# A change to a kernel

A Trainium2 kernel in raw Bass. Each change is traced through the code before it is run; then its result is given, and at the end why.

## The inputs

From the reference program:

~~~python
kernel_name = 'mk_seq_postln_d1_jaxref_r4_79ec0b'
_drawn_inputs = setup_inputs
def setup_inputs(seed: int=0):
    np.random.seed(seed)
    _w = jnp.asarray
    def _L0_attn_setup():
        import jax, jax.numpy as jnp
        import numpy as np
        H = 16
        DK = 128
        DV = 128
        M = 64
        EPS = 1e-05
        CLAMP = 32.0
        ROPE_BASE = 10000.0
        def _rope(x, cos, sin):
            x1, x2 = jnp.split(x, 2, axis=-1)
            return jnp.concatenate([x1 * cos - x2 * sin, x2 * cos + x1 * sin], axis=-1)
        key = jax.random.key(seed)
        ks = jax.random.split(key, 9)
        B, T, D = (1, 512, 512)
        sc = 0.02
        return {'hidden_states': jax.random.normal(ks[0], (B, T, D), jnp.float32), 'Wq': jax.random.normal(ks[1], (H * DK, D), jnp.float32) * sc, 'Wk': jax.random.normal(ks[2], (H * DK, D), jnp.float32) * sc, 'Wv': jax.random.normal(ks[3], (H * DV, D), jnp.float32) * sc, 'Wg': jax.random.normal(ks[4], (H * DV, D), jnp.float32) * sc, 'Wo': jax.random.normal(ks[5], (D, H * DV), jnp.float32) * sc, 'Ws1': jax.random.normal(ks[6], (16, D), jnp.float32) * sc, 'Ws2': jax.random.normal(ks[7], (H * M, 16), jnp.float32) * sc, 'bs2': jnp.zeros((H * M,), jnp.float32), 'g_norm_weight': jnp.ones((DV,), jnp.float32)}
    _L0_attn_in = _L0_attn_setup()
    def _L0_ffn_setup():
        import jax, jax.numpy as jnp
        import numpy as np
        key = jax.random.key(seed)
        k1, k2, k3, k4 = jax.random.split(key, 4)
        B, S, D_IN, D_OUT = (4, 1024, 512, 512)
        x = jax.random.normal(k1, (B, S, D_IN), dtype=jnp.float32)
        weight = jax.random.normal(k2, (D_OUT, D_IN), dtype=jnp.float32) * 0.02
        scale_weight = jax.random.uniform(k3, (D_OUT,), dtype=jnp.float32, minval=0.5, maxval=1.5)
        bias = jax.random.normal(k4, (D_OUT,), dtype=jnp.float32) * 0.02
        return {'x': x, 'weight': weight, 'scale_weight': scale_weight, 'bias': bias}
    _L0_ffn_in = _L0_ffn_setup()
    _d = {'L0_attn_hidden_states': _L0_attn_in['hidden_states'], 'L0_attn_Wq': _L0_attn_in['Wq'], 'L0_attn_Wk': _L0_attn_in['Wk'], 'L0_attn_Wv': _L0_attn_in['Wv'], 'L0_attn_Wg': _L0_attn_in['Wg'], 'L0_attn_Wo': _L0_attn_in['Wo'], 'L0_attn_Ws1': _L0_attn_in['Ws1'], 'L0_attn_Ws2': _L0_attn_in['Ws2'], 'L0_attn_bs2': _L0_attn_in['bs2'], 'L0_attn_g_norm_weight': _L0_attn_in['g_norm_weight'], 'L0_ffn_weight': _L0_ffn_in['weight'], 'L0_ffn_scale_weight': _L0_ffn_in['scale_weight'], 'L0_ffn_bias': _L0_ffn_in['bias']}
    _x0 = _d['L0_attn_hidden_states']
    _d['L0_attn_hidden_states'] = jax.random.normal(jax.random.fold_in(jax.random.key(seed), 1), (4, 512, 512), dtype=_x0.dtype)
    del _x0
    return _d
def setup_inputs(seed=0):
    import zlib
    import numpy as np
    out = dict(_drawn_inputs(seed))
    spreads = {'L0_attn_bs2': (0.0, 0.8), 'L0_attn_g_norm_weight': (1.0, 0.2)}
    factors = {'L0_attn_Wq': 8.0,
     'L0_attn_Wk': 8.0,
     'L0_attn_Ws1': 8.0,
     'L0_attn_Ws2': 8.0,
     'L0_ffn_bias': 3.39}
    for name, (base, spread) in spreads.items():
        noise = np.random.default_rng([zlib.crc32(name.encode()), seed]).standard_normal(out[name].shape)
        drawn = base * np.exp(spread * noise) if base else spread * noise
        out[name] = jnp.asarray(drawn.astype(out[name].dtype))
    for name, factor in factors.items():
        out[name] = (out[name] * factor).astype(out[name].dtype)
    return out
~~~

## The kernel

This version passes the check below. Parts that the changes do not touch are left out, as marked.

~~~python
from contextlib import ExitStack
import concourse.bass as bass
from concourse import mybir
P = 128
BATCH, T, D = 4, 512, 512
HEADS, DK, DV, M = 16, 128, 128, 64
RANK = 16
HG = 4
GROUPS = HEADS // HG
CB = T // P
CHUNKS = BATCH * CB
STEPS = GROUPS * CHUNKS
KT = D // P
F = HG * DK
H = HG * M
CLAMP, EPS = 32.0, 1e-5
SCALE = DK ** -0.5
WQ, WK, WV, WG, WO = range(5)
F32 = mybir.dt.float32
F32R = mybir.dt.float32r
ALU = mybir.AluOpType
ACT = mybir.ActivationFunctionType
AX = mybir.AxisListType
SMALL = {}
# ... lines 25 to 28 left out
SMALL_COLS = SMALL["ws2"][1]
TABLE_COLS = SMALL["ws2"][0]
def gated_slot_attention_block(nc, hs_cols, hs_rows, w_groups, ws1, small_in, ffn_w, ffn_scale, ffn_bias, out):
    with ExitStack() as ctx:
        def sb(name, cols, dt=F32):
            return ctx.enter_context(nc.sbuf_tensor(name, [P, cols], dt))
        def bank(name):
            return ctx.enter_context(nc.psum_tensor(name, [P, 512], F32))
        def sem(name):
            return ctx.enter_context(nc.semaphore(name))
        x_dram = nc.dram_tensor("x_scratch", (1 + CHUNKS + STEPS, P, D), F32, kind="Internal").ap()
# ... lines 40 to 42 left out
        w_raw = [sb(f"w_raw{s}", KT * F) for s in range(2)]
        ws2_part = sb("ws2_part", HEADS * M, F32R)
        wf_hi, wf_lo = w_hi[WQ], w_lo[WQ]
        small = sb("small_ops", SMALL_COLS)
        cos_t, sin_t, cos_q, sin_q, keep, ident, gn, one_row, u_of_own, u_of_hi, w_of_own, w_of_hi, ws2_raw = [small[:, a:b] for a, b in SMALL.values()]
        ident_keep = sb("ident_keep", 2 * P, F32R)
        minus_half = sb("minus_half", HG)
        ws1_raw = sb("ws1_raw", KT * 64)
        scale_row = sb("scale_row", D)
        u_rounded, u_scaled = sb("u_rounded", P, F32R), sb("u_scaled", P)
        u_all = sb("u_all", CHUNKS * P, F32R)
        masked, o_sq, kT = [sb(n, F)[:, :] for n in ("masked", "o_sq", "kT")]
        gate = [sb(f"gate{s}", F)[:, :] for s in range(2)]
        kv = [sb(f"kv{s}", 2 * F)[:, :] for s in range(2)]
        prob, okT, s_clip = [sb(n, H)[:, :] for n in ("prob", "okT", "s_clip")]
        es = [sb(f"es{s}", H)[:, :] for s in range(2)]
        hs_raw = [sb(f"hs_raw{s}", KT * P) for s in range(2)]
        hs_hi = [sb(f"hs_hi{s}", KT * 2 * P, F32R) for s in range(2)]
        hs_lo = [sb(f"hs_lo{s}", KT * 2 * P, F32R) for s in range(2)]
# ... lines 62 to 75 left out
        part = [sb(f"part{s}", D) for s in range(2)]
        bank_qv, bank_kg, bank_t, bank_a, bank_c, bank_e = [
            bank(n) for n in ("bank_qv", "bank_kg", "bank_t", "bank_a", "bank_c", "bank_e")]
        s1_acc = bank_e[:, 0:H]
        esT_acc, cumsT_acc = [bank_e[:, :].rearrange("p (r k t) -> p r k t", r=2, k=2)[:, :, k, :] for k in range(2)]
        bank_wo = ctx.enter_context(nc.psum_tensor("bank_wo", [P, 1024], F32))
        bank_s, bank_o = bank_wo[:, 0:512], bank_wo[:, 512:1024]
        slots_acc = okT_acc = bank_wo[:, H:2 * H]
        ok_acc = bank_wo[:, 512:512 + H]
        u_acc = bank_wo[:, 512:512 + P]
        def w2_of(h):
            start = 512 * (h % 2) + P * (h // 2)
            return bank_wo[:, start:start + P]
        def o_of(h):
            start = 512 * (h % 2) + H + P * (h // 2)
            return bank_wo[:, start:start + P]
        def okT_of(h):
            rows, at = slice(64 * (h % 2), 64 * (h % 2) + 64), H + P * (h // 2)
            return bank_wo[rows, at:at + P]
        def paired(bank_half):
            return bank_wo[:, :].rearrange("p (e k r x) -> p e k r x", e=2, k=2, x=P)[:, :, bank_half, :, :]
        def by_parity(ap):
            return ap.rearrange("p (r e x) -> p e r x", e=2, x=P)
        LAST = 4
        bias_row = rope_b
        def quarters(t):
            return [t[:, D * s:D * s + D] for s in range(LAST)]
        x_row, x1, x1T_hi, x1T_lo = [quarters(t) for t in (w_raw[1], w_raw[0], w_hi[2], w_lo[2])]
        x1_bias, y_row, z = [[t[:, :] for t in four] for four in (
            (qT[0][:, 0:D], kv[0][:, 0:D], kv[1][:, 0:D], qT[0][:, D:2 * D]), (kT, kv[0][:, D:2 * D], kv[1][:, D:2 * D], o_sq), (gate[0], gate[1], masked, rope_a))]
        banks_T, banks_ffn = (bank_c, bank_e, bank_a, bank_s), (bank_qv, bank_kg, bank_t, bank_o)
        FIRST, SECOND = 0, 1
        STATS, MEAN_VAR, VAR_EPS, NEG_MEAN, RSTD, SHIFT, ROWS = range(7)
        norms = []
        for name in ("first", "second"):
            norms.append([[sb(f"{name}_{what}{s}", n) for s in range(LAST)] for what, n in
                          (("stats", 6), ("mean_var", 2), ("var_eps", 1), ("neg_mean", 1), ("rstd", 1), ("shift", 1))])
        const_in, ws1_in, ws2_in, scale_in = sem("const_in"), sem("ws1_in"), sem("ws2_in"), sem("scale_in")
        part_in = [sem(f"part_in{s}") for s in range(2)]
        first_in = [[sem(f"first_in{s}_{k}") for k in range(KT)] for s in range(2)]
        first_hi_made, first_lo_made = sem("first_hi_made"), sem("first_lo_made")
        stored = [sem(f"stored{s}") for s in range(2)]
        hs_in = [sem(f"hs_in{s}") for s in range(2)]
        w_in = [sem(f"w_in{s}") for s in range(2)]
        halves_set, consts_made, ws2_made = sem("halves_set"), sem("consts_made"), sem("ws2_made")
        u_mm, u_hi_made, u_made = sem("u_mm"), sem("u_hi_made"), sem("u_made")
        hs_hi_made, hs_lo_made = sem("hs_hi_made"), sem("hs_lo_made")
        w_hi_made, w_lo_made, wk_lo_made, wo_hi_made, wo_lo_made = [
            sem(n) for n in ("w_hi_made", "w_lo_made", "wk_lo_made", "wo_hi_made", "wo_lo_made")]
        q_mm, k_mm, v_mm, g_mm, s_mm, out_mm = [sem(n) for n in ("q_mm", "k_mm", "v_mm", "g_mm", "s_mm", "out_mm")]
        a_mm, okT_mm, w2_mm, o_mm, states_mm, sumT_mm = [
            sem(n) for n in ("a_mm", "okT_mm", "w2_mm", "o_mm", "states_mm", "sumT_mm")]
        kT_mm, pT_mm, ok_mm, oT_mm, s1_mm = [sem(n) for n in ("kT_mm", "pT_mm", "ok_mm", "oT_mm", "s1_mm")]
        s1_made = sem("s1_made")
        q_turned, q_summed, k_turned, k_summed = [sem(n) for n in ("q_turned", "q_summed", "k_turned", "k_summed")]
        kT_made, v_made, states_made, a_masked, w2_masked = [
# ... lines 132 to 137 left out
        o_squared, sq_summed, eps_scaled, var_made, rms_made, o_gated_made, o_norm_made = [
            sem(n) for n in ("o_squared", "sq_summed", "eps_scaled", "var_made", "rms_made", "o_gated_made",
                             "o_norm_made")]
# ... lines 141 to 150 left out
        LOOP_STORES = [STEPS // 2, STEPS // 2]
        def parts_of(slot, n):
            return n - 1 if slot == 0 else n
        def done(u, c, ahead=0):
            return u * CB + (c + 1 + ahead)
        def carried(u, c):
            return u * (CB - 1) + (c + 1)
        def all_steps_in_line(body):
            for u in range(GROUPS * BATCH):
                g, b = divmod(u, BATCH)
                last = b == BATCH - 1
                changes = last and g < GROUPS - 1
                for c in range(CB):
                    body(u, g, b, c, changes, CB if changes or not last else CB - 1 - c)
        SLOT = {WQ: 1, WK: 0, WV: 1, WG: 0, WO: 0}
        def wo_in(g, b):
            return g * 6 + b + 1
        def next_raw_in(m, g):
            return g * 6 + (5 if m == WK else 6) if SLOT[m] == 0 else g * 2 + (1 if m == WQ else 2)
        def first_quarter(m, k):
            return slice(F * k, F * k + F), 16 * (1 if m in (WQ, WK) else 2), KT * m + k + 1
        FFN_RAW_IN = 2 * GROUPS - 1
        def pair_of(j):
            return (j - 1) // 2 % 2, (j - 1) % 2
        def in_pair(pair, j):
            buffer, e = pair_of(j)
            return pair[buffer][:, :].rearrange("p (k e t) -> p k e t", e=2, t=P)[:, :, e, :]
        def tiles_of(ap):
            return ap.rearrange("p (k t) -> p k t", t=P)
        def hs_loaded(j):
            return 16 * ((j - 1) // 2 + 1)
        def half_of(n):
            return (n - 1) // 2, (n - 1) % 2
        def per_head(ap, n=HG):
            return ap.rearrange("p (h x) -> p h x", h=n)
        def over_heads(ap, n=HG):
            return ap.unsqueeze(1).broadcast_to([P, n, ap.shape[1]])
        def over_columns(ap, n):
            return ap.unsqueeze(2).broadcast_to([P, ap.shape[1], n])
        def last_phase(eng, lag_max, tick, begin=LAST, before=LAST, after={}):
            for t in range(begin, before):
                tick(t, t % LAST)
# ... lines 193 to 199 left out
        def staged(t, s, lag):
            return t - lag, (s - lag) % LAST, not isinstance(t, int) or 0 <= t - lag < CHUNKS
        def kv_of(slot, which):
            return kv[slot].rearrange("p (h e x) -> p h e x", e=2, x=P)[:, :, which, :]
        block = ctx.enter_context(nc.Block())
        @block.sync
        def _(sp):
            def load_hs(slot, chunk):
                sp.dma_start(hs_raw[slot][:, :], hs_cols[chunk]).then_inc(hs_in[slot], 16)
            def load_x(slot, row):
                sp.dma_start(part[slot][:, :], row).then_inc(part_in[slot], 16)
            def load_w(m, g):
                sp.dma_start(w_raw[SLOT[m]][:, :], w_groups[g, m]).then_inc(w_in[SLOT[m]], 16)
            def w_split(hi, lo):
                sp.wait_ge(w_hi_made, hi)
                sp.wait_ge(w_lo_made, lo)
            def load_first(m, k):
                cols, _, _ = first_quarter(m, k)
                sp.dma_start(w_raw[SLOT[m]][:, cols], w_groups[0, m][:, cols]).then_inc(first_in[SLOT[m]][k], 16)
            load_hs(0, 0)
            load_hs(1, 1)
# ... lines 221 to 224 left out
            sp.dma_start(small[:, 0:TABLE_COLS], small_in[:, 0:TABLE_COLS]).then_inc(const_in, 16)
            sp.dma_start(ws1_raw[:, :], ws1).then_inc(ws1_in, 16)
            for k in range(KT):
                sp.wait_ge(first_lo_made, KT * WQ + k + 1)
# ... lines 229 to 233 left out
            for slot in range(2):
                sp.wait_ge(hs_lo_made, slot + 1)
                sp.wait_ge(u_mm, slot + 1)
                load_hs(slot, slot + 2)
            sp.wait_ge(first_lo_made, KT * WG + KT)
            load_w(WO, 0)
            def load_row(j, s):
                sp.dma_start(x_row[s], x_dram[j + (1 + STEPS)]).then_inc(x_in[s], 16)
            def row_free(j):
                sp.wait_ge(norm_sems[FIRST][ROWS], j + (1 - LAST))
            def step(u, g, b, c, last, left):
                if left == CB - 1:
# ... lines 246 to 250 left out
                    for j in range(LAST):
                        load_row(j, j)
                if not left:
                    sp.wait_ge(k_summed, STEPS)
                    sp.dma_start(bias_row[:, :], ffn_bias.partition_broadcast(P)).then_inc(bias_in, 16)
                i = done(u, c)
                if i + 4 <= STEPS:
                    sp.wait_ge(hs_hi_made, i + 2)
                    sp.wait_ge(hs_lo_made, i + 2)
                    if i + 2 <= CHUNKS:
                        sp.wait_ge(u_mm, i + 2)
                    load_hs(c % 2, (i + 3) % CHUNKS)
                if c == 0 and last:
                    load_w(WQ, g + 1)
                if c == 3 and last:
                    sp.wait_ge(wk_lo_made, g + 1)
                    load_w(WG, g + 1)
                if c == 1 and left >= CB:
                    sp.wait_ge(wo_hi_made, u + 1)
                    sp.wait_ge(wo_lo_made, u + 1)
# ... lines 271 to 282 left out
                if row:
                    sp.wait_ge(part_made, row)
                    sp.dma_start(x_dram[row + CHUNKS], part[c % 2][:, :]).then_inc(stored[c % 2], 16)
                if c == 3 and last:
                    w_split(g * 4 + 4, g * 3 + 3)
# ... lines 288 to 292 left out
            sp.wait_ge(part_made, STEPS)
            sp.dma_start(x_dram[STEPS + CHUNKS], part[0][:, :]).then_inc(stored[0], 16)
            for s in range(2):
                sp.wait_ge(stored[s], 16 * LOOP_STORES[s])
# ... lines 297 to 300 left out
            for s in range(LAST):
                sp.wait_ge(z_out[s], 16 * CHUNKS // LAST)
        @block.gpsimd
        def _(pool):
            pool.memset(minus_half[:, :], -0.5).then_inc(halves_set, 1)
            def hs_split(j):
                pool.wait_ge(hs_hi_made, j)
                pool.tensor_tensor(in_pair(hs_lo, j), tiles_of(hs_raw[(j - 1) % 2][:, :]),
                                   in_pair(hs_hi, j).bitcast(F32), ALU.subtract).then_inc(hs_lo_made, 1)
            def q_sum(n):
                pair, half = half_of(n)
                pool.wait_ge(q_turned, n)
                pool.tensor_tensor(qT[pair % 2][:, F * half:F * half + F], rope_a[:, :], rope_b[:, :], ALU.add
                                   ).then_inc(q_summed, 1)
            def k_sum(slot, n):
                pool.wait_ge(k_turned, n)
                pool.tensor_tensor(kv_of(slot, 0), per_head(rope_a[:, :]), per_head(rope_b[:, :]), ALU.add).then_inc(k_summed, 1)
            def es_split(slot, n):
                pool.wait_ge(es_hi_made, n)
                pool.tensor_tensor(es_lo[slot][:, :], es[slot][:, :], es_hi[slot][:, :].bitcast(F32),
                                   ALU.subtract).then_inc(es_lo_made, 1)
# ... lines 322 to 329 left out
            def tick(t, s):
                j, slot, there = staged(t, s, 2)
                if there:
                    pool.wait_ge(norm_sems[FIRST][ROWS], j + 1)
                    pool.tensor_tensor(x1_bias[slot], x1[slot], bias_row[:, :], ALU.add).then_inc(biased_made, 1)
                for which, lag in ((FIRST, 0), (SECOND, 4)):
                    j, slot, there = staged(t, s, lag)
                    if there:
                        var_eps, rstd = norms[which][VAR_EPS][slot], norms[which][RSTD][slot]
                        pool.wait_ge(norm_sems[which][VAR_EPS], j + 1)
                        pool.tensor_tensor(rstd[:, :], var_eps[:, :], minus_half[:, 0:1], ALU.pow
                                           ).then_inc(norm_sems[which][RSTD], 1)
            def o_norm(j):
                pool.wait_ge(o_gated_made, j)
                pool.wait_ge(var_made, j)
                pool.tensor_tensor(rms[:, :], var[:, :], minus_half[:, :], ALU.pow).then_inc(rms_made, 1)
                pool.wait_ge(rms_made, j)
                pool.tensor_tensor(per_head(o_gated[:, :]), per_head(o_gated[:, :]), over_columns(rms[:, :], DV),
                                   ALU.mult).then_inc(o_norm_made, 1)
            def step(u, g, b, c, last, left):
                if done(u, c) > 1:
# ... lines 351 to 370 left out
                    tick(2, 2)
                    tick(3, 3)
            all_steps_in_line(step)
            o_norm(STEPS)
            last_phase(pool, 4, tick)
        @block.scalar
        def _(act):
            def copy(dst, src, scale=1.0):
                return act.activation(dst, src, ACT.Copy, scale=scale)
            def u_hi(n):
                act.wait_ge(u_mm, n)
                if n > 1:
                    act.wait_ge(u_made, n - 1)
                act.activation(u_rounded[:, :], u_acc, ACT.Identity, bias=one_row).then_inc(u_hi_made, 1)
                copy(u_scaled[:, :], u_acc, u_of_own).then_inc(u_hi_made, 1)
            def ws2_hi(a, b):
                copy(ws2_low[:, a:b], ws2_raw[:, a:b]).then_inc(ws2_made, 1)
                copy(ws2_raw[:, a:b], ws2_raw[:, a:b], w_of_own).then_inc(ws2_made, 1)
            def first_hi(m):
                for k in range(KT):
                    cols, loaded, _ = first_quarter(m, k)
                    act.wait_ge(first_in[SLOT[m]][k], loaded)
                    copy(w_hi[m][:, cols], w_raw[SLOT[m]][:, cols]).then_inc(first_hi_made, 1)
            def w_split(m, loads):
                act.wait_ge(w_in[SLOT[m]], 16 * loads)
                copy(w_hi[m][:, :], w_raw[SLOT[m]][:, :]).then_inc(w_hi_made, 1)
            def hs_split(j):
                act.wait_ge(hs_in[(j - 1) % 2], hs_loaded(j))
                copy(in_pair(hs_hi, j), tiles_of(hs_raw[(j - 1) % 2][:, :])).then_inc(hs_hi_made, 1)
            def exp_s(slot, n):
                act.wait_ge(s_clipped, n)
                act.activation(es[slot][:, :], s_clip[:, :], ACT.Exp).then_inc(es_made, 1)
                act.wait_ge(es_made, n)
                copy(es_hi[slot][:, :], es[slot][:, :]).then_inc(es_hi_made, 1)
            def from_bank(dst, src, wait, n, made):
                act.wait_ge(wait, n)
                copy(dst, src).then_inc(made, 1)
            def two(ap):
                return ap.rearrange("p (r t) -> p r t", r=2)
            def turned(slot, n, first):
                act.wait_ge(sumT_mm, n)
                copy(two(esT[:, :]), esT_acc).then_inc(esT_made, 1)
                if first:
                    copy(two(cumsT[slot][:, :]), cumsT_acc).then_inc(cumsT_made, 2)
                else:
                    for r in range(2):
                        act.activation(cumsT[slot][:, P * r:P * r + P], cumsT_acc[:, r, :], ACT.Identity,
                                       bias=cumsT[1 - slot][:, P * r + P - 1:P * r + P]).then_inc(cumsT_made, 1)
            for k in (1, 3):
                cols, _, _ = first_quarter(WQ, k)
                act.dma_start(w_raw[SLOT[WQ]][:, cols], w_groups[0, WQ][:, cols]).then_inc(first_in[SLOT[WQ]][k], 16)
            act.wait_ge(halves_set, 1)
            copy(sum_sq[:, :], minus_half[:, :])
# ... lines 424 to 428 left out
            u_hi(1)
            u_hi(2)
            first_hi(WV)
            copy(ident_keep[:, 0:P], ident).then_inc(consts_made, 1)
            copy(ident_keep[:, P:2 * P], keep).then_inc(consts_made, 1)
            act.wait_ge(ws2_in, 16)
            ws2_hi(0, H)
            first_hi(WG)
            exp_s(0, 1)
            hs_split(3)
            hs_split(4)
            from_bank(kv_of(0, 1), per_head(bank_qv[:, :]), v_mm, 1, v_made)
            act.wait_ge(g_mm, 1)
            act.activation(gate[0][:, :], bank_kg[:, :], ACT.Tanh, scale=0.5).then_inc(th_made, 1)
            turned(0, 1, True)
            from_bank(kT[:, :], bank_t[:, :], kT_mm, 1, kT_made)
            ws2_hi(H, GROUPS * H)
            def rows(which, j, slot, src, dst):
                neg_mean, rstd, shift = [norms[which][k][slot] for k in (NEG_MEAN, RSTD, SHIFT)]
                act.wait_ge(norm_sems[which][RSTD], j + 1)
                act.activation(shift[:, :], neg_mean[:, :], ACT.Copy, scale=rstd[:, 0:1]
                               ).then_inc(norm_sems[which][SHIFT], 1)
                act.wait_ge(norm_sems[which][SHIFT], j + 1)
                act.activation(dst, src, ACT.Identity, bias=shift[:, 0:1], scale=rstd[:, 0:1]
                               ).then_inc(norm_sems[which][ROWS], 1)
            def turned_x1(j, slot):
                act.wait_ge(x1T_mm, j + 1)
                copy(x1T_hi[slot], banks_T[slot][:, :]).then_inc(x1T_hi_made, 1)
            def tick(t, s, turn=True):
                j, slot, there = staged(t, s, 1)
                if there and turn:
                    turned_x1(j, slot)
                j, slot, there = staged(t, s, 0)
                if there:
                    rows(FIRST, j, slot, x_row[slot], x1[slot])
                j, slot, there = staged(t, s, 4)
                if there:
                    if not isinstance(j, int) or j >= LAST:
                        act.wait_ge(z_out[slot], (j - slot) * (16 // LAST))
                    rows(SECOND, j, slot, y_row[slot], z[slot])
                    act.wait_ge(norm_sems[SECOND][ROWS], j + 1)
                    act.dma_start(out[j], z[slot]).then_inc(z_out[slot], 16)
            def step(u, g, b, c, last, left):
                i, n = done(u, c), done(u, c, 1)
                if last and c == 3:
                    w_split(WV, next_raw_in(WV, g))
                if c % 2 and i + 4 <= STEPS:
                    hs_split(i + 3)
                if c:
                    from_bank(s1[:, :], s1_acc, s1_mm, carried(u, c - 1), s1_made)
                if not left:
                    tick(1, 1)
                if i > 1:
                    from_bank(oT_hi, bank_t[:, :], oT_mm, i - 1, oT_hi_made)
                if not left:
                    tick(2, 2)
                if i + 2 <= CHUNKS:
                    u_hi(i + 2)
                if last and c == 1:
                    act.wait_ge(q_mm, i + 2)
                    w_split(WQ, next_raw_in(WQ, g))
                if last and c == 3:
                    w_split(WG, next_raw_in(WG, g))
                if left == CB - 2:
                    act.wait_ge(wf_scaled_made, KT)
                    act.wait_ge(q_mm, STEPS)
                    copy(wf_hi[:, :], w_raw[1][:, :]).then_inc(wf_hi_made, 1)
                act.wait_ge(ok_shifted, i)
                act.activation(prob, prob, ACT.Exp).then_inc(prob_made, 1)
# ... lines 498 to 502 left out
                if c == 0:
                    if i > 1:
                        act.wait_ge(out_mm, i - 1)
                    act.wait_ge(w_in[0], wo_in(g, b) * 16)
                    copy(wo_hi[:, :], w_raw[0][:, :], gn).then_inc(wo_hi_made, 1)
                if left == 1:
                    tick(0, 0)
# ... lines 510 to 522 left out
            all_steps_in_line(step)
            turned_x1(3, 3)
            from_bank(oT_hi, bank_o[:, :], oT_mm, STEPS, oT_hi_made)
            tick(4, 0, turn=False)
            last_phase(act, 4, tick, begin=5, before=2 * LAST)
        @block.vector
        def _(dve):
            def minus_hi(dst, src, hi):
                return dve.tensor_tensor(dst, src, hi.bitcast(F32), ALU.subtract)
            def u_lo(n):
                dve.wait_ge(u_hi_made, 2 * n)
                dve.scalar_tensor_tensor(u_all[:, P * (n - 1):P * n], u_rounded[:, :].bitcast(F32), u_of_hi,
                                         u_scaled[:, :], ALU.mult, ALU.add).then_inc(u_made, 1)
            def ws2_lo(a, b, n):
                dve.wait_ge(ws2_made, n)
                dve.scalar_tensor_tensor(ws2_part[:, a:b], ws2_low[:, a:b].bitcast(F32), w_of_hi,
                                         ws2_raw[:, a:b], ALU.mult, ALU.add).then_inc(ws2_made, 1)
            def first_lo(m):
                for k in range(KT):
                    cols, _, quarters_made = first_quarter(m, k)
                    dve.wait_ge(first_hi_made, quarters_made)
                    minus_hi(w_lo[m][:, cols], w_raw[SLOT[m]][:, cols], w_hi[m][:, cols]).then_inc(first_lo_made, 1)
            def rotate(chunk, bank_in, turned, n):
                halves = "p (r x) -> p r x"
# ... lines 547 to 574 left out
            def w_split(m, n):
                dve.wait_ge(w_hi_made, n)
                minus_hi(w_lo[m][:, :], w_raw[SLOT[m]][:, :], w_hi[m][:, :]).then_inc(w_lo_made, 1)
            def w_split_half(m, n, half):
                dve.wait_ge(w_hi_made, n)
                cols = slice(KT * F // 2 * half, KT * F // 2 * (half + 1))
                part_made = minus_hi(w_lo[m][:, cols], w_raw[SLOT[m]][:, cols], w_hi[m][:, cols])
                if half:
                    part_made.then_inc(w_lo_made, 1)
            def lo(dst, src, hi, hi_made, n, made):
                dve.wait_ge(hi_made, n)
                minus_hi(dst, src, hi).then_inc(made, 1)
            def clip(n):
                dve.wait_ge(s_mm, n)
                dve.tensor_scalar(s_clip[:, :], slots_acc, CLAMP, -CLAMP, ALU.min, ALU.max).then_inc(s_clipped, 1)
            def make_gate(slot, n):
                dve.wait_ge(th_made, n)
                dve.scalar_tensor_tensor(gate[slot][:, :], gate[slot][:, :], 1.0, bank_kg[:, :], ALU.add, ALU.mult
                                         ).then_inc(gate_made, 1)
            def make_enz(slot, n):
                dve.wait_ge(cumsT_made, 2 * n)
                dve.reciprocal(enzT[:, :], cumsT[slot][:, :])
            def mask_a(n):
                dve.wait_ge(a_mm, n)
                dve.tensor_tensor(per_head(masked[:, :]), per_head(bank_a[:, :]), over_heads(keep), ALU.mult
                                  ).then_inc(a_masked, 1)
            def mask_w2(n):
                dve.wait_ge(w2_mm, n)
                dve.tensor_tensor(by_parity(masked[:, :]), paired(0),
                                  keep.unsqueeze(1).unsqueeze(1).broadcast_to([P, 2, 2, P]), ALU.mult
                                  ).then_inc(w2_masked, 1)
# ... lines 606 to 612 left out
            u_lo(2)
            first_lo(WV)
            ws2_lo(0, H, 2)
            rotate_k(0, 1)
            clip(1)
            first_lo(WG)
            make_enz(0, 1)
            make_gate(0, 1)
            mask_a(1)
            ws2_lo(H, GROUPS * H, 5)
            def scale_ffn():
                dve.wait_ge(w_in[1], 16 * FFN_RAW_IN)
                dve.wait_ge(scale_in, 16)
                for k in range(KT):
                    cols = slice(D * k, D * k + D)
                    dve.tensor_tensor(w_raw[1][:, cols], w_raw[1][:, cols], scale_row[:, :], ALU.mult
                                      ).then_inc(wf_scaled_made, 1)
            def split_ffn():
                dve.wait_ge(wf_hi_made, 1)
                minus_hi(wf_lo[:, :], w_raw[1][:, :], wf_hi[:, :]).then_inc(wf_lo_made, 1)
            def stats(which, slot, row):
                dve.bn_stats(norms[which][STATS][slot][:, :], row).then_inc(norm_sems[which][STATS], 1)
            def mean_var(which, slot):
                dve.bn_aggr(norms[which][MEAN_VAR][slot][:, :], norms[which][STATS][slot][:, :]
                            ).then_inc(norm_sems[which][MEAN_VAR], 1)
            def norm_factors(which, j, slot):
                moments, var_eps, neg_mean = [norms[which][k][slot] for k in (MEAN_VAR, VAR_EPS, NEG_MEAN)]
                dve.wait_ge(norm_sems[which][MEAN_VAR], j + 1)
                dve.tensor_scalar(neg_mean[:, :], moments[:, 0:1], -1.0, None, ALU.mult)
                dve.tensor_scalar(var_eps[:, :], moments[:, 1:2], EPS, None, ALU.add
                                  ).then_inc(norm_sems[which][VAR_EPS], 1)
            def tick(t, s):
                first, second, middle = [staged(t, s, lag) for lag in (0, 4, 2)]
                if first[2]:
                    j, slot, _ = first
                    dve.wait_ge(x_in[slot], (j - slot) * (16 // LAST) + 16)
                    stats(FIRST, slot, x_row[slot])
                if second[2]:
                    j, slot, _ = second
                    dve.wait_ge(ffn_mm, j + 1)
                    dve.wait_ge(biased_made, j + 1)
                    dve.tensor_tensor(y_row[slot], banks_ffn[slot][:, :], x1_bias[slot], ALU.add).then_inc(y_made, 1)
                    dve.wait_ge(y_made, j + 1)
                    stats(SECOND, slot, y_row[slot])
                if first[2]:
                    dve.wait_ge(norm_sems[FIRST][STATS], first[0] + 1)
                if second[2]:
                    dve.wait_ge(norm_sems[SECOND][STATS], second[0] + 1)
                if middle[2]:
                    j, slot, _ = middle
                    lo(x1T_lo[slot], banks_T[slot][:, :], x1T_hi[slot], x1T_hi_made, j + 1, x1T_lo_made)
                for which, (j, slot, there) in ((FIRST, first), (SECOND, second)):
                    if there:
                        mean_var(which, slot)
                for which, (j, slot, there) in ((FIRST, first), (SECOND, second)):
                    if there:
                        norm_factors(which, j, slot)
            def step(u, g, b, c, last, left):
# ... lines 671 to 673 left out
                if i + 2 <= STEPS:
                    dve.wait_ge(k_summed, i)
                    rotate_q(i + 2, bank_qv)
                dve.wait_ge(okT_mm, i)
                dve.scalar_tensor_tensor(okT, okT_acc, SCALE, enzT[:, :], ALU.mult, ALU.mult).then_inc(ok_scaled, 1)
                if i > 1:
                    lo(oT_lo, bank_t[:, :], oT_hi, oT_hi_made, i - 1, oT_lo_made)
                if not left:
                    tick(2, 2)
                if i + 2 <= CHUNKS:
                    u_lo(i + 2)
                if last and c == 3:
                    w_split_half(WV, g * 4 + 3, 1)
                dve.wait_ge(ok_mm, i)
                dve.tensor_reduce(ok_max[:, :], per_head(ok_acc), AX.X, ALU.max).then_inc(ok_maxed, 1)
                dve.wait_ge(ok_maxed, i)
                dve.tensor_tensor(per_head(prob), per_head(ok_acc), over_columns(ok_max[:, :], M), ALU.subtract
                                  ).then_inc(ok_shifted, 1)
                if left:
                    rotate_k((c + 1) % CB, n)
                    clip(n)
                dve.wait_ge(prob_made, i)
                dve.tensor_reduce(p_sum[:, :], per_head(prob), AX.X, ALU.add).then_inc(prob_summed, 1)
                dve.wait_ge(pT_mm, i)
                dve.tensor_tensor(pT[:, :], bank_t[:, 0:H], enzT[:, :], ALU.mult).then_inc(pT_made, 1)
                dve.wait_ge(prob_summed, i)
                dve.scalar_tensor_tensor(eps_sum[:, :], p_sum[:, :], 4 * EPS, p_sum[:, :], ALU.mult, ALU.mult
# ... lines 701 to 726 left out
                dve.tensor_tensor(by_parity(o_gated[:, :]), paired(1), by_parity(gate[c % 2]), ALU.mult
                                  ).then_inc(o_gated_made, 1)
                dve.tensor_reduce(sum_sq[:, :], per_head(o_sq[:, :]), AX.X, ALU.add).then_inc(sq_summed, 1)
                dve.wait_ge(sq_summed, i)
                dve.wait_ge(eps_scaled, i)
# ... lines 732 to 740 left out
            def last_oT():
                lo(oT_lo, bank_o[:, :], oT_hi, oT_hi_made, STEPS, oT_lo_made)
            def last_part():
                dve.wait_ge(out_mm, STEPS)
                dve.wait_ge(part_in[0], STEPS // 2 * 16)
                dve.tensor_tensor(part[0][:, :], bank_a[:, :], part[0][:, :], ALU.add).then_inc(part_made, 1)
# ... lines 747 to 752 left out
        def _(pe):
            def product(dst, lhs, rhs, start=True, stop=True, **kw):
                for n, (x, y) in enumerate(((lhs[0], rhs[0]), (lhs[0], rhs[1]), (lhs[1], rhs[0]))):
                    mm = pe.matmul(dst, x, y, start=start and n == 0, stop=stop and n == 2, **kw)
                return mm
            def cols(pair, a, n):
                return tuple(t[:, a:a + n] for t in pair)
            def chunk_tile(j, k):
                buffer, e = pair_of(j)
                return cols((hs_hi[buffer], hs_lo[buffer]), 2 * P * k + P * e, P)
            def project_q(n, dst, k):
                pair, half = half_of(n)
                hi, lo = cols((hs_hi[pair % 2], hs_lo[pair % 2]), 2 * P * k, 2 * P)
                for x in range(2):
                    w_cols = slice(F * k + P * (2 * half + x), F * k + P * (2 * half + x) + P)
                    out_cols = dst[:, 2 * P * x:2 * P * x + 2 * P]
                    pe.matmul(out_cols, w_hi[WQ][:, w_cols], hi, start=k == 0 and x == 0, stop=False,
                              skip_group_check=True)
                    pe.matmul(out_cols, w_hi[WQ][:, w_cols], lo, start=False, stop=False, skip_group_check=True)
                    mm = pe.matmul(out_cols, w_lo[WQ][:, w_cols], hi, start=False, stop=k == KT - 1,
                                   skip_group_check=True)
                return mm
            def project(m, dst, j):
                for k in range(KT):
                    mm = product(dst[:, :], chunk_tile(j, k),
                                 cols((w_hi[m], w_lo[m]), F * k, F), start=k == 0, stop=k == KT - 1)
                return mm
            def transposes(src, n=HG, apart=P):
                for h in range(n):
                    mm = pe.transpose(bank_t[:, P * h:P * h + P], src[:, apart * h:apart * h + P], ident)
                return mm
            def w_ready(hi, lo):
                pe.wait_ge(w_hi_made, hi)
                pe.wait_ge(w_lo_made, lo)
            def turn_and_sum(slot, n):
                pe.wait_ge(es_hi_made, n)
# ... lines 789 to 794 left out
            def s2_of(h):
                at = 2 * P * (h // 2) + P
                return states[64 * (h % 2):64 * (h % 2) + 64, at:at + P]
            def qT_of(j, h):
                buffer, e = pair_of(j)
                return qT[buffer][:, 2 * P * h + P * e:2 * P * h + P * e + P]
            def scores(n):
                pe.wait_ge(kT_made, n)
                pe.wait_ge(q_summed, 2 * ((n - 1) // 2) + 2)
                for h in range(HG):
                    mm = pe.matmul(bank_a[:, P * h:P * h + P], kT[:, P * h:P * h + P], qT_of(n, h),
                                   start=True, stop=True)
                mm.then_inc(a_mm, 1)
            def low_rank(slot):
                for k in range(KT):
                    mm = pe.matmul(u_acc[64 * (k % 2):64 * (k % 2) + 64, :], ws1_raw[:, 64 * k:64 * k + 64],
                                   hs_raw[slot][:, P * k:P * k + P], start=k < 2, stop=k >= 2, skip_group_check=True)
                mm.then_inc(u_mm, 1)
            def first_project(m, dst):
                for k in range(KT):
                    pe.wait_ge(first_lo_made, KT * m + k + 1)
                    mm = product(dst[:, :], chunk_tile(1, k), cols((w_hi[m], w_lo[m]), F * k, F),
                                 start=k == 0, stop=k == KT - 1)
                return mm
            pe.wait_ge(hs_hi_made, 2)
# ... lines 820 to 828 left out
            low_rank(0)
            pe.wait_ge(u_hi_made, 2)
            low_rank(1)
            pe.wait_ge(const_in, 16)
            pe.wait_ge(q_turned, 1)
            first_project(WV, bank_qv).then_inc(v_mm, 1)
            pe.wait_ge(ws2_made, 3)
            pe.wait_ge(u_made, 2)
            pe.matmul(slots_acc, u_all[:, 0:P], ws2_part[:, 0:H], start=True, stop=True).then_inc(s_mm, 1)
            pe.wait_ge(k_turned, 1)
            first_project(WG, bank_kg).then_inc(g_mm, 1)
# ... lines 840 to 845 left out
            def ffn(j, slot):
                pe.wait_ge(x1T_lo_made, j + 1)
                for k in range(KT):
                    mm = product(banks_ffn[slot][:, :], cols((x1T_hi[slot], x1T_lo[slot]), P * k, P),
                                 cols((wf_hi, wf_lo), D * k, D), start=k == 0, stop=k == KT - 1)
                mm.then_inc(ffn_mm, 1)
            def turn_x1(j, slot):
                pe.wait_ge(norm_sems[FIRST][ROWS], j + 1)
                for k in range(KT):
                    mm = pe.transpose(banks_T[slot][:, P * k:P * k + P], x1[slot][:, P * k:P * k + P], ident)
                mm.then_inc(x1T_mm, 1)
            def tick(t, s):
                j, slot, there = staged(t, s, 2)
                if there:
                    ffn(j, slot)
                j, slot, there = staged(t, s, 0)
                if there:
                    turn_x1(j, slot)
            def step(u, g, b, c, last, left):
# ... lines 865 to 867 left out
                if i + 2 <= STEPS:
                    pair, _ = half_of(i + 2)
                    pe.wait_ge(hs_hi_made, 2 * pair + 2)
                    pe.wait_ge(hs_lo_made, 2 * pair + 2)
                    pe.wait_ge(v_made, i)
                    if last and c == 2:
                        w_ready(g * 4 + 1, g * 3 + 1)
                    for k in range(KT):
                        mm = project_q(i + 2, bank_qv, k)
                    mm.then_inc(q_mm, 1)
                if not left:
                    pe.wait_ge(states_made, carried(u, c - 1))
                    turn_x1(0, 0)
                if c:
                    pe.wait_ge(states_made, carried(u, c - 1))
                    pe.wait_ge(cumsT_made, 2 * i)
                    for r in range(2):
                        mm = pe.transpose(s1_acc[:, P * r:P * r + P], states[:, 2 * P * r:2 * P * r + P], ident)
                    mm.then_inc(s1_mm, 1)
                pe.wait_ge(a_masked, i)
# ... lines 888 to 893 left out
                if i > 1:
                    pe.wait_ge(o_norm_made, i - 1)
                    transposes(o_gated).then_inc(oT_mm, 1)
                if c:
                    pe.wait_ge(s1_made, carried(u, c - 1))
                    for h in range(HG):
                        mm = pe.matmul(okT_of(h), s1[:, M * h:M * h + M], qT_of(i, h), start=False, stop=True,
                                       skip_group_check=True)
                    mm.then_inc(okT_mm, 1)
                if i + 2 <= CHUNKS:
                    low_rank(now)
                if not left:
                    pe.wait_ge(cumsT_made, 2 * i)
                    turn_x1(1, 1)
                if left:
                    pe.wait_ge(gate_made, i)
                    if last and c == CB - 1:
                        pe.wait_ge(wk_lo_made, g + 1)
                    project(WK, bank_kg, n).then_inc(k_mm, 1)
                pe.wait_ge(ok_scaled, i)
                if i + 2 <= CHUNKS:
                    pe.wait_ge(u_hi_made, 2 * (i + 2))
                for r in range(2):
                    mm = pe.transpose(ok_acc[:, P * r:P * r + P], okT[:, P * r:P * r + P], ident)
                mm.then_inc(ok_mm, 1)
                if not left:
                    pe.wait_ge(wf_lo_made, 1)
                    ffn(0, 0)
                if left:
                    if last and c == CB - 1:
                        pe.wait_ge(ws2_made, 6)
                    u_cols = slice(P * (i % CHUNKS), P * (i % CHUNKS) + P)
                    pe.matmul(slots_acc, u_all[:, u_cols], ws2_cols(g, last and c == CB - 1), start=True,
                              stop=True).then_inc(s_mm, 1)
                    if i + 2 <= STEPS:
                        pe.wait_ge(q_turned, i + 2)
# ... lines 930 to 987 left out
            def ws2_cols(g, next_group):
                g = g + 1 if next_group else g
                return ws2_part[:, bass.ds(g * H, H)]
# ... lines 991 to 999 left out
            def last_out():
                pe.wait_ge(oT_lo_made, STEPS)
                for h in range(HG):
                    mm = product(bank_a[:, :], cols((oT_hi, oT_lo), P * h, P), cols((wo_hi, wo_lo), D * h, D),
                                 start=h == 0, stop=h == HG - 1)
                mm.then_inc(out_mm, 1)
# ... lines 1006 to 1008 left out
def kernel(**inputs):
# ... lines 1010 to 1012 left out
    def arr(name):
        return np.ascontiguousarray(inputs[name])
    hs = arr("L0_attn_hidden_states").reshape(CHUNKS, P, D)
    hs_cols = hs.reshape(CHUNKS, P, KT, P).transpose(0, 3, 2, 1).reshape(CHUNKS, P, KT * P)
    def grouped(w):
        return w.reshape(GROUPS, F, KT, P).transpose(0, 3, 2, 1).reshape(GROUPS, P, KT * F)
# ... lines 1019 to 1066 left out
    args = [nc.dram_tensor(n, a.shape, mybir.dt.from_np(a.dtype), kind="ExternalInput").ap() for n, a in arrays.items()]
    out = nc.dram_tensor("out", (CHUNKS, P, D), F32, kind="ExternalOutput").ap()
# ... lines 1069 to 1072 left out
~~~

## The check

Each version is built for the chip and then run in the instruction-level simulator with its race detector on. The run must end, and the outputs must be finite and agree with the reference within bounds. A version can fail by a data race, a semaphore race, a deadlock, NaN or inf, wrong values, a read of memory that it has not written, or a refusal by the build. The simulator fills memory that was never written with NaN and refuses most reads of bytes that still belong to an earlier tile.

## Change 1, to the kernel above

~~~diff
--- before.py
+++ after.py
@@ -49,7 +49,8 @@
         minus_half = sb("minus_half", HG)
         ws1_raw = sb("ws1_raw", KT * 64)
         scale_row = sb("scale_row", D)
-        u_rounded, u_scaled = sb("u_rounded", P, F32R), sb("u_scaled", P)
+        ws1_split = sb("ws1_split", KT * P, F32R)
+        u_rounded, u_scaled = sb("u_rounded", 2 * P, F32R), sb("u_scaled", 2 * P)
         u_all = sb("u_all", CHUNKS * P, F32R)
         masked, o_sq, kT = [sb(n, F)[:, :] for n in ("masked", "o_sq", "kT")]
         gate = [sb(f"gate{s}", F)[:, :] for s in range(2)]
@@ -82,7 +83,7 @@
         bank_s, bank_o = bank_wo[:, 0:512], bank_wo[:, 512:1024]
         slots_acc = okT_acc = bank_wo[:, H:2 * H]
         ok_acc = bank_wo[:, 512:512 + H]
-        u_acc = bank_wo[:, 512:512 + P]
+        u_acc = bank_wo[:, 512:512 + 2 * P]
         def w2_of(h):
             start = 512 * (h % 2) + P * (h // 2)
             return bank_wo[:, start:start + P]
@@ -108,8 +109,8 @@
         STATS, MEAN_VAR, VAR_EPS, NEG_MEAN, RSTD, SHIFT, ROWS = range(7)
         norms = []
         for name in ("first", "second"):
-            norms.append([[sb(f"{name}_{what}{s}", n) for s in range(LAST)] for what, n in
-                          (("stats", 6), ("mean_var", 2), ("var_eps", 1), ("neg_mean", 1), ("rstd", 1), ("shift", 1))])
+            four = [sb(f"{name}_norm{s}", 12) for s in range(LAST)]
+            norms.append([[t[:, a:z] for t in four] for a, z in ((0, 6), (6, 8), (8, 9), (9, 10), (10, 11), (11, 12))])
         const_in, ws1_in, ws2_in, scale_in = sem("const_in"), sem("ws1_in"), sem("ws2_in"), sem("scale_in")
         part_in = [sem(f"part_in{s}") for s in range(2)]
         first_in = [[sem(f"first_in{s}_{k}") for k in range(KT)] for s in range(2)]
@@ -119,6 +120,7 @@
         w_in = [sem(f"w_in{s}") for s in range(2)]
         halves_set, consts_made, ws2_made = sem("halves_set"), sem("consts_made"), sem("ws2_made")
         u_mm, u_hi_made, u_made = sem("u_mm"), sem("u_hi_made"), sem("u_made")
+        ws1_hi_made, ws1_lo_made = sem("ws1_hi_made"), sem("ws1_lo_made")
         hs_hi_made, hs_lo_made = sem("hs_hi_made"), sem("hs_lo_made")
         w_hi_made, w_lo_made, wk_lo_made, wo_hi_made, wo_lo_made = [
             sem(n) for n in ("w_hi_made", "w_lo_made", "wk_lo_made", "wo_hi_made", "wo_lo_made")]
@@ -177,6 +179,12 @@
             return pair[buffer][:, :].rearrange("p (k e t) -> p k e t", e=2, t=P)[:, :, e, :]
         def tiles_of(ap):
             return ap.rearrange("p (k t) -> p k t", t=P)
+        def ws1_of(which):
+            return ws1_split[:, :].rearrange("p (k e x) -> p k e x", e=2, x=64)[:, :, which, :]
+        def ws1_tiles():
+            return ws1_raw[:, :].rearrange("p (k x) -> p k x", x=64)
+        def has_low_rank(i):
+            return i % 2 == 1 and i + 3 <= CHUNKS
         def hs_loaded(j):
             return 16 * ((j - 1) // 2 + 1)
         def half_of(n):
@@ -257,8 +265,6 @@
                 if i + 4 <= STEPS:
                     sp.wait_ge(hs_hi_made, i + 2)
                     sp.wait_ge(hs_lo_made, i + 2)
-                    if i + 2 <= CHUNKS:
-                        sp.wait_ge(u_mm, i + 2)
                     load_hs(c % 2, (i + 3) % CHUNKS)
                 if c == 0 and last:
                     load_w(WQ, g + 1)
@@ -377,12 +383,14 @@
         def _(act):
             def copy(dst, src, scale=1.0):
                 return act.activation(dst, src, ACT.Copy, scale=scale)
-            def u_hi(n):
+            def u_hi(n, chunks=1):
                 act.wait_ge(u_mm, n)
-                if n > 1:
-                    act.wait_ge(u_made, n - 1)
-                act.activation(u_rounded[:, :], u_acc, ACT.Identity, bias=one_row).then_inc(u_hi_made, 1)
-                copy(u_scaled[:, :], u_acc, u_of_own).then_inc(u_hi_made, 1)
+                if n > chunks:
+                    act.wait_ge(u_made, n - chunks)
+                cols = slice(0, P * chunks)
+                act.activation(u_rounded[:, cols], u_acc[:, cols], ACT.Identity, bias=one_row
+                               ).then_inc(u_hi_made, chunks)
+                copy(u_scaled[:, cols], u_acc[:, cols], u_of_own).then_inc(u_hi_made, chunks)
             def ws2_hi(a, b):
                 copy(ws2_low[:, a:b], ws2_raw[:, a:b]).then_inc(ws2_made, 1)
                 copy(ws2_raw[:, a:b], ws2_raw[:, a:b], w_of_own).then_inc(ws2_made, 1)
@@ -435,6 +443,7 @@
             ws2_hi(0, H)
             first_hi(WG)
             exp_s(0, 1)
+            copy(ws1_of(0), ws1_tiles()).then_inc(ws1_hi_made, 1)
             hs_split(3)
             hs_split(4)
             from_bank(kv_of(0, 1), per_head(bank_qv[:, :]), v_mm, 1, v_made)
@@ -478,12 +487,12 @@
                     from_bank(s1[:, :], s1_acc, s1_mm, carried(u, c - 1), s1_made)
                 if not left:
                     tick(1, 1)
+                if has_low_rank(i):
+                    u_hi(i + 3, 2)
                 if i > 1:
                     from_bank(oT_hi, bank_t[:, :], oT_mm, i - 1, oT_hi_made)
                 if not left:
                     tick(2, 2)
-                if i + 2 <= CHUNKS:
-                    u_hi(i + 2)
                 if last and c == 1:
                     act.wait_ge(q_mm, i + 2)
                     w_split(WQ, next_raw_in(WQ, g))
@@ -529,10 +538,11 @@
         def _(dve):
             def minus_hi(dst, src, hi):
                 return dve.tensor_tensor(dst, src, hi.bitcast(F32), ALU.subtract)
-            def u_lo(n):
+            def u_lo(n, chunks=1):
                 dve.wait_ge(u_hi_made, 2 * n)
-                dve.scalar_tensor_tensor(u_all[:, P * (n - 1):P * n], u_rounded[:, :].bitcast(F32), u_of_hi,
-                                         u_scaled[:, :], ALU.mult, ALU.add).then_inc(u_made, 1)
+                cols = slice(0, P * chunks)
+                dve.scalar_tensor_tensor(u_all[:, P * (n - chunks):P * n], u_rounded[:, cols].bitcast(F32), u_of_hi,
+                                         u_scaled[:, cols], ALU.mult, ALU.add).then_inc(u_made, chunks)
             def ws2_lo(a, b, n):
                 dve.wait_ge(ws2_made, n)
                 dve.scalar_tensor_tensor(ws2_part[:, a:b], ws2_low[:, a:b].bitcast(F32), w_of_hi,
@@ -619,6 +629,8 @@
             make_enz(0, 1)
             make_gate(0, 1)
             mask_a(1)
+            dve.wait_ge(ws1_hi_made, 1)
+            minus_hi(ws1_of(1), ws1_tiles(), ws1_of(0)).then_inc(ws1_lo_made, 1)
             ws2_lo(H, GROUPS * H, 5)
             def scale_ffn():
                 dve.wait_ge(w_in[1], 16 * FFN_RAW_IN)
@@ -680,8 +692,8 @@
                     lo(oT_lo, bank_t[:, :], oT_hi, oT_hi_made, i - 1, oT_lo_made)
                 if not left:
                     tick(2, 2)
-                if i + 2 <= CHUNKS:
-                    u_lo(i + 2)
+                if has_low_rank(i):
+                    u_lo(i + 3, 2)
                 if last and c == 3:
                     w_split_half(WV, g * 4 + 3, 1)
                 dve.wait_ge(ok_mm, i)
@@ -805,9 +817,18 @@
                     mm = pe.matmul(bank_a[:, P * h:P * h + P], kT[:, P * h:P * h + P], qT_of(n, h),
                                    start=True, stop=True)
                 mm.then_inc(a_mm, 1)
+            def low_rank_pair(n):
+                pair, _ = half_of(n)
+                for k in range(KT):
+                    hi, lo = cols((hs_hi[pair % 2], hs_lo[pair % 2]), 2 * P * k, 2 * P)
+                    pe.matmul(u_acc, ws1_split[:, P * k:P * k + P], hi, start=k == 0, stop=False,
+                              skip_group_check=True)
+                    mm = pe.matmul(u_acc[0:64, :], ws1_split[:, P * k:P * k + 64], lo, start=False,
+                                   stop=k == KT - 1, skip_group_check=True)
+                mm.then_inc(u_mm, 2)
             def low_rank(slot):
                 for k in range(KT):
-                    mm = pe.matmul(u_acc[64 * (k % 2):64 * (k % 2) + 64, :], ws1_raw[:, 64 * k:64 * k + 64],
+                    mm = pe.matmul(u_acc[64 * (k % 2):64 * (k % 2) + 64, 0:P], ws1_raw[:, 64 * k:64 * k + 64],
                                    hs_raw[slot][:, P * k:P * k + P], start=k < 2, stop=k >= 2, skip_group_check=True)
                 mm.then_inc(u_mm, 1)
             def first_project(m, dst):
@@ -875,6 +896,11 @@
                     for k in range(KT):
                         mm = project_q(i + 2, bank_qv, k)
                     mm.then_inc(q_mm, 1)
+                if has_low_rank(i):
+                    pe.wait_ge(ws1_lo_made, 1)
+                    if i > 1:
+                        pe.wait_ge(o_gated_made, i - 1)
+                    low_rank_pair(i + 2)
                 if not left:
                     pe.wait_ge(states_made, carried(u, c - 1))
                     turn_x1(0, 0)
@@ -900,8 +926,6 @@
                         mm = pe.matmul(okT_of(h), s1[:, M * h:M * h + M], qT_of(i, h), start=False, stop=True,
                                        skip_group_check=True)
                     mm.then_inc(okT_mm, 1)
-                if i + 2 <= CHUNKS:
-                    low_rank(now)
                 if not left:
                     pe.wait_ge(cumsT_made, 2 * i)
                     turn_x1(1, 1)
@@ -911,8 +935,8 @@
                         pe.wait_ge(wk_lo_made, g + 1)
                     project(WK, bank_kg, n).then_inc(k_mm, 1)
                 pe.wait_ge(ok_scaled, i)
-                if i + 2 <= CHUNKS:
-                    pe.wait_ge(u_hi_made, 2 * (i + 2))
+                if has_low_rank(i):
+                    pe.wait_ge(u_hi_made, 2 * (i + 3))
                 for r in range(2):
                     mm = pe.transpose(ok_acc[:, P * r:P * r + P], okT[:, P * r:P * r + P], ident)
                 mm.then_inc(ok_mm, 1)
~~~

### Trace

1. The hunks, in order.
   - `ws1_split` is added (512 F32R columns), and `u_rounded` and `u_scaled` grow to 256 columns.
   - `u_acc` grows to `bank_wo[:, 512:768]`.
   - The small norm tensors become slices of a 12-column tensor per slot.
   - Semaphores `ws1_hi_made` and `ws1_lo_made` are added, with helpers `ws1_of`, `ws1_tiles`, `has_low_rank`.
   - Sync drops the `u_mm` wait before `load_hs`.
   - ACT: `u_hi` takes a pair and moves before the oT copy; a ws1 copy is added.
   - DVE: `u_lo` takes a pair; a ws1 subtraction is added.
   - PE: `low_rank_pair` runs early in odd steps, `low_rank(now)` is removed, and the wait before `ok_acc` changes.

2. Space and names. Growth is 2048 + 512 + 512 = 3072 bytes per partition, less what 48 tiny tensors save by becoming 8. The declarations are partly left out, so no total can be formed. In the norms comprehension, `t`, `a`, `z` are local, so no outer name is altered. The slices (0,6), (6,8), (8,9), (9,10), (10,11), (11,12) match widths 6, 2, 1, 1, 1, 1 in index order STATS to SHIFT. Their bytes stay disjoint.

3. Who fills `ws1_split`? ACT runs `copy(ws1_of(0), ws1_tiles()).then_inc(ws1_hi_made, 1)` over [128, 4, 64] views. Its `ws1_raw` input has landed if `low_rank(0)` could read it, and ACT earlier waits on `u_mm` in `u_hi(1)`. PE's own `ws1_in` wait lies in left-out lines. DVE waits `ws1_hi_made` 1 and writes `ws1_of(1)`, and PE waits `ws1_lo_made` 1, which implies both halves. Column `P*k` starts hi (64), and `P*k+64` starts lo (64). All three are legal SBUF operands.

4. Does the arithmetic hold? Before, rows 0-63 held the even-k sum and rows 64-127 the odd-k sum. The product with `ws2_part` adds both row groups, so each group must carry the same weights. Now rows 0-63 get ws1_hi·hs_hi + ws1_hi·hs_lo, and rows 64-127 get ws1_lo·hs_hi. Their total is u without the lo·lo term, as in `product`. A constant in `one_row` is added per row exactly as before.

5. PSUM bits. `start=k == 0` on a 128-row output clears the bits of bank columns 512:1024 in all four quadrants, then sets them for 256 columns. The `[0:64, :]` matmul with `start=False` then adds, and so do k = 1, 2, 3. Rows 64-127 never see `stop=True`. The Trainium skill's PSUM page says `last_mm` has no observable effect, and `skip_group_check=True` is on both calls. A remaining doubt is how the builder treats that group, but nothing printed makes it fail.

6. Chunk indices.
   - Step i=1: `low_rank_pair(3)` gives pair 1, so it reads `hs_hi[1]`, chunks 3 and 4. The preceding projection waited `hs_hi_made` and `hs_lo_made` at 4. `u_mm` goes 2 to 4; `u_hi(4, 2)` waits 4 and `u_made` 2. `u_hi_made` goes 4, 6, 8. `u_lo(4, 2)` waits 8, writes `u_all[:, 256:512]`, and `u_made` becomes 4.
   - Step i=7: `low_rank_pair(9)` gives pair 4, buffer 0, chunks 9 and 10; `u_mm` becomes 10. `u_hi(10, 2)` waits `u_made` 8, and `u_lo` writes 1024:1280.
   - Step i=13: chunks 15 and 16, `u_all[:, 1792:2048]`, which ends the buffer exactly. i=15 gives 18 > 16, so nothing runs. Every chunk from 3 to 16 is made once.

7. Are the chunks ready for use? At step i, `slots_acc` reads chunk i+1. Chunk 2 is covered by the prologue's `pe.wait_ge(u_made, 2)`. Chunk 3 is read at step 2 after `pe.wait_ge(ok_scaled, 2)`. DVE increments that in step 2, behind its step 1 `u_lo` in a strict FIFO queue, and that `u_lo` precedes a chain of DVE semaphores PE has awaited. Chunk 4 is later still.

8. Can the early write to bank 512:1024 meet a reader? At i=1 the old reader is ACT's `u_hi(2)`; PE has passed `u_made` 2, which follows `u_hi_made` 4. At i=3, readers in step 2 are DVE on `ok_acc` and on `paired(0)`, then `paired(1)` for `o_gated`. PE waits `o_gated_made` 2. What about the squaring for `o_sq`? The printed `tensor_reduce` of `o_sq` directly follows the `o_gated` instruction with no wait between, so any wait on the squaring is ahead of `o_gated`, or the squaring is itself a DVE instruction ahead of it. The weaker wait still covers it.

9. Can PE write that bank before ACT has read u? `okT_of` lies at 256:512, the first bank, and `s1_acc` is in `bank_e`. The next printed write is the `ok_acc` transpose, after `u_hi_made` at 2*(i+3), or 8 for i=1. Both ACT reads are finished by then. Lines 888 to 893 are left out; they stood ahead of the `o_norm_made` wait before this change too, and nothing printed puts them in the second bank.

10. Deadlock? PE in step i now waits `o_gated_made` i-1 before the s1 transposes. That value comes from DVE step i-1, fed by PE work already issued; the printed parts of that step need nothing of PE step i. ACT in step i waits `s1_mm` and then `u_mm`; PE emits u before s1, so both arrive. ACT's u work stands before its `oT_mm` wait, while PE's `u_hi_made` wait stands after its oT transposes, so no ring forms. DVE reaches `u_lo` after okT and oT_lo, neither needing `u_made`. ACT's `u_made` i+1 was produced in step i-2.

11. The dropped waits. `load_hs(c % 2, ...)` at step i overwrites chunk i+2 in `hs_raw`. Only the hi and lo splits read it now, both awaited at i+2. The prologue readers `low_rank(0)` and `low_rank(1)` keep `sp.wait_ge(u_mm, slot + 1)`. The new reader of `hs_hi[1]` at step 1 is done before ACT passes `u_mm` 4, and chunk 7's split comes at step 4. Steps past 16 already ran with no u work, so the other orderings do not rest on those waits.

12. Semaphore races: `u_mm` has only PE increments, `u_hi_made` only ACT, `u_made` only DVE, all monotone. Increments of 2 on an engine instruction already occur for `cumsT_made`.

13. Weighing. No printed line leads to a fault. The riskiest new access is `low_rank_pair` writing bank columns 512:768 early in the step; `pe.wait_ge(o_gated_made, i - 1)` closes it. Residual doubt lies with unseen lines, the SBUF total and the unclosed group. The forecast is a pass.

Verdict before the run: it passes the check (chance of passing: 86 in 100).

### Result

The version passed the check. It also gave the right result on a Trainium2 chip.

## Why change 1 passed

A near version failed with a data race:

~~~text
PsumBankConflict: PSUM bank conflict (core 0): PE WRITE(bank_wo) and the earlier Activation READ(bank_wo) both use PSUM bank 7, partitions 0-31, and nothing orders them: the earlier instruction is Activation instruction #69 and engine PE is only synchronized with Activation instructions through #68.
Prior Instruction I-1703 : ACT Activation wait:S[o_mm]>=2 out=[dt.float32@o_sq_set:[[512, 128], [128, 2], [256, 2], [1, 128]]] in=[dt.float32@bank_wo_set+256:[[1024, 128], [512, 2], [1, 256]], 0, 1, 0] func=ActivationFunctionType.Square  update:S[o_squared]++1
[cut]
~~~

From that version to this one:

~~~diff
--- before.py
+++ after.py
@@ -899,4 +899,6 @@
                 if has_low_rank(i):
                     pe.wait_ge(ws1_lo_made, 1)
+                    if i > 1:
+                        pe.wait_ge(o_gated_made, i - 1)
                     low_rank_pair(i + 2)
                 if not left:
~~~

The easiest place to break is the second bank of `bank_wo`. `low_rank_pair` now writes `bank_wo[:, 512:768]` early in odd steps, while readers of the previous step may still be in that bank. The line that keeps it right is `pe.wait_ge(o_gated_made, i - 1)`.

The near version lacks only that line and its `if i > 1:`. Its message names an Activation `Square`, I-1703, which waits for `o_mm` at 2 and so belongs to step 2. It reads from offset 256 with a step of 512, which is columns 256:512 and 768:1024. The PE write is unnamed; likely it is `low_rank_pair(5)` at step 3. The columns are disjoint, but the bank and partitions are shared. The message's rule, which the PSUM page also states, is that two engines need an order per bank, not per address.

The wait covers the ACT read indirectly. `o_gated` on the Vector engine is followed with no wait by the `tensor_reduce` of `o_sq`, so the wait for `o_squared` must stand ahead of `o_gated`. That wait itself is in left-out lines; the clean run agrees with it. The old `low_rank(now)` stood behind `pe.wait_ge(o_norm_made, i - 1)`, and `o_norm` waits for `o_gated_made`.

The trace in hindsight. The forecast was right. Step 8 decided it: it asked about the squaring, inferred its order from the `o_sq` reduction that follows `o_gated`, and closed it with `o_gated_made`. It did not know the engine; the message shows it is ACT. That inference, step 9 on the lines before the `o_norm_made` wait, step 10 on the rest of the previous step, and step 3 on `ws1_in` rested partly on left-out lines. The recount agrees: pairs at i=1, 3, ..., 13 make chunks 3 to 16, and `u_made` goes 2, 4, ..., 16. The result settles the doubts over the SBUF total and over rows 64-127 that never see `stop=True`: the build accepted the first, the run passed with the second, and the chip gave the right result.

To carry over. When a matmul is moved earlier into a shared PSUM bank, list every other engine's last read or write of that bank, disjoint columns included, and check that a wait ahead of the matmul covers each, directly or through another engine's wait.
